# A change to a kernel

A Trainium2 kernel in raw Bass. Each change is traced through the code before it is run; then its result is given, and at the end why.

## The inputs

From the reference program:

~~~python
kernel_name = 'mk_hybrid_d1_jaxref_r8_1a0f43'
~~~

The reference program's inputs, by name, type and shape:

~~~text
L0_attn_a_x: float32 [2, 1024, 256]
L0_attn_a_Wq: float32 [256, 256]
L0_attn_a_Wk: float32 [256, 256]
L0_attn_a_Wv: float32 [256, 256]
L0_attn_a_Wo: float32 [256, 256]
L0_attn_b_attn_norm_w: float32 [256]
L0_attn_b_Wq: float32 [256, 256]
L0_attn_b_Wk: float32 [256, 256]
L0_attn_b_Wv: float32 [256, 256]
L0_attn_b_conv_q: float32 [256, 4]
L0_attn_b_conv_k: float32 [256, 4]
L0_attn_b_conv_v: float32 [256, 4]
L0_attn_b_Wbeta: float32 [32, 256]
L0_attn_b_out_norm_w: float32 [256]
L0_attn_b_Wout: float32 [256, 256]
L0_attn_b_mlp_norm_w: float32 [256]
L0_attn_b_Wgate: float32 [704, 256]
L0_attn_b_Wup: float32 [704, 256]
L0_attn_b_Wdown: float32 [256, 704]
L0_ffn_w_up_q: int32 [1024, 256]
L0_ffn_w_up_scale: float32 [1024, 4]
L0_ffn_b_up: float32 [1024]
L0_ffn_w_up_lora_a: float32 [256, 16]
L0_ffn_w_up_lora_b: float32 [16, 1024]
L0_ffn_w_down_q: int32 [256, 1024]
L0_ffn_w_down_scale: float32 [256, 16]
L0_ffn_b_down: float32 [256]
L0_ffn_w_down_lora_a: float32 [1024, 16]
L0_ffn_w_down_lora_b: float32 [16, 256]
~~~

## The kernel

This version passes the check below. Parts that the changes do not touch are left out, as marked.

~~~python
import concourse.bass as bass
from concourse import mybir
from contextlib import ExitStack
F32 = mybir.dt.float32
BF16 = mybir.dt.bfloat16
I32 = mybir.dt.int32
ACT = mybir.ActivationFunctionType
ALU = mybir.AluOpType
AX = mybir.AxisListType
B, T, D = 2, 1024, 256
H, DK = 32, 8
W = 128
NB = T // W
BT = B * W
KT = D // 128
HH = D // 128
HPH = H // HH
# ... lines 18 to 24 left out
C = 4
NC_ = W // C
VH = 2
VR = DK // VH
PAIRS_K = [(i, j) for j in range(C - 1) for i in range(j + 1, C)]
KV = DK + VR
PAIRS_Q = [(i, j) for i in range(C) for j in range(i + 1)]
NPK, NPQ = len(PAIRS_K), len(PAIRS_Q)
# ... lines 33 to 42 left out
VE = DK + 1
# ... lines 44 to 54 stand in the diff
    with ExitStack() as ctx:
        def sb(name, shape, dt=F32):
            return ctx.enter_context(nc.sbuf_tensor(name, shape, dt))
        def sem(name):
            return ctx.enter_context(nc.semaphore(name))
# ... lines 60 to 65 left out
        ident = sb("ident", [128, 128])
        ones = sb("ones", [128, 128])
# ... lines 68 to 73 stand in the diff
        eps = sb("eps", [128, 6])
        wqkv_a = sb("wqkv_a", [128, KT, 3 * D])
        wo_a = sb("wo_a", [128, KT, D])
# ... lines 77 to 88 left out
        tok = sb("tok", [128, B, D])
        feat = sb("feat", [128, KT, B, W])
        tok_c = sb("tok_c", [128, B, D])
# ... lines 92 to 95 left out
        rstd = sb("rstd", [128, B])
# ... lines 97 to 101 left out
        rstd_c = sb("rstd_c", [128, B])
# ... lines 103 to 107 left out
        z_c = sb("z_c", [128, B, D])
        hid = sb("hid", [128, FT, BT])
        hid_c = sb("hid_c", [128, HALF, BT])
# ... lines 111 to 124 stand in the diff
        tri_mask_f = probs[:, 0, 0:2 * W]
# ... lines 126 to 140 left out
        first = lane_buf[:].rearrange("p (c v i k) -> p c v i k", v=VR, i=C, k=DK + 1)
# ... lines 142 to 149 left out
        bank = [ctx.enter_context(nc.psum_tensor(f"bank{i}", [128, 512], F32)) for i in range(8)]
# ... lines 151 to 166 left out
        vstep = sem("vstep")
# ... lines 168 to 177 left out
        tok_ready = sem("tok_ready")
        turned = sem("turned")
        feat_ready = sem("feat_ready")
# ... lines 181 to 186 stand in the diff
        pieces_out = sem("pieces_out")
        stacks_in = [sem(f"stacks_in{r}") for r in range(RING)]
        pad_in = sem("pad_in")
        stack_init = sem("stack_init")
        sq_rstd = sem("sq_rstd")
        scores1 = sem("scores1")
        max_done = sem("max_done")
        mpieces_ready = sem("mpieces_ready")
        m_turned = sem("m_turned")
        m_copied = sem("m_copied")
        m_in = [sem(f"m_in{r}") for r in range(RING)]
# ... lines 198 to 239 left out
        y_ready = sem("y_ready")
        xy_ready = sem("xy_ready")
        var_c_ready = sem("var_c_ready")
        rstd_c_ready = sem("rstd_c_ready")
        tok_c_ready = sem("tok_c_ready")
# ... lines 245 to 259 left out
        N_UNITS = B * H // 2
# ... lines 261 to 289 left out
        def terms_of(engine, cs, steps=range(C)):
            qc = q_l[:].rearrange("p k (c i) -> p i c k", i=C)
            n_c = cs.stop - cs.start
            for i in steps:
                for v in range(VR):
                    engine.tensor_tensor(out_terms[:, v, :, i, 0:DK], state[:, cs, v, :, C], qc[:, i, cs, :], ALU.mult)
                last = engine.tensor_tensor(
                    out_terms[:, :, :, i, DK:DK + C],
                    mm_[:, i, :, cs].rearrange("p j (o c) -> p o c j", o=1).broadcast_to([128, VR, n_c, C]),
                    u_l[:, cs].rearrange("p c v j -> p v c j"), ALU.mult)
            return last
        def slot(n, g):
            return (n * NG + g) % RING
        def turns(n, g):
            return (n * NG + g) // RING + 1
        @block.sync
        def _(sp):
# ... lines 307 to 322 left out
                        "(h d) t -> d h t", d=DK)).then_inc(stacks_in[r], 16)
            def load_pad(n, r):
                sp.dma_start(k_stack[PADROW:PADROW + 1, r],
                             a["pad_row"][:, n * W:(n + 2) * W].rearrange("a (o t) -> a o t", o=1)
                             .broadcast_to([1, HPH, 2 * W])).then_inc(pad_in, 16)
            def next_stacks(n, g):
                sp.wait_ge(scores2, (n * NG + g - RING + 1) * UPG)
                load_stacks(n, g)
                if n == 1 and g < RING:
                    load_pad(1, slot(n, g))
            def pieces_to_dram(n):
                sp.wait_ge(piece3, n * 2 + 2)
# ... lines 335 to 342 left out
            def load_max(n, g):
                sp.wait_ge(m_copied, n * NG + g + 1)
                for j in range(3):
                    sp.dma_start(q_stack[MROW + j:MROW + j + 1, slot(n, g)], m_rows[j * HPH:(j + 1) * HPH, g % 2, :]
                                 ).then_inc(m_in[slot(n, g)], 16)
# ... lines 348 to 355 left out
            def to_lanes_dma(n, after_c):
# ... lines 357 to 366 left out
                for src, dst in ((lane_q, q_l), (lane_k, k_l)):
                    sp.dma_start(dst[:].rearrange("p k t -> p (k t)"),
                                 src.rearrange("b hh (h o d) t -> (b hh h) o (d t)", o=1, d=DK)
                                 .broadcast_to([B * H, VH, DK * W])).then_inc(lanes_in, 16)
                sp.dma_start(v_l[:].rearrange("p k t -> p (k t)"),
                             lane_v.rearrange("b hh (h v) t -> (b hh h) (v t)", v=VR)).then_inc(lanes_in, 16)
            def body(t, scan=True, following=True, front=True):
# ... lines 374 to 380 stand in the diff
                    next_stacks(t + 2, 0)
                if following:
# ... lines 383 to 395 stand in the diff
                if t + 3 < NB:
                    load_x(t + 3)
                if scan:
# ... lines 399 to 420 left out
            for g in range(RING):
                load_stacks(0, g)
# ... lines 423 to 430 stand in the diff
            body(NB - 2, front=False)
            body(NB - 1, following=False, front=False)
            sp.wait_ge(out_stored, 16 * NB + 16)
        @block.gpsimd
        def _(pool):
# ... lines 436 to 442 left out
            pool.memset(state[:, NC_], 0.0).then_inc(zeroed, 1)
            pool.sem_clear(gstep)
            steps = 0
            def done(ins):
                nonlocal steps
                steps += 1
                ins.then_inc(gstep, 1)
                pool.wait_ge(gstep, steps)
# ... lines 451 to 498 left out
        def _(act):
# ... lines 500 to 515 left out
            def done(ins):
                nonlocal steps
                steps += 1
                ins.then_inc(astep, 1)
                act.wait_ge(astep, steps)
# ... lines 521 to 529 left out
            def norm_a(n, k):
                act.wait_ge(vars_ready, n * 2 + k)
                rsqrt(rstd[:], mv[:, :, 1], lnv[:], 0, 1.0).then_inc(rstd_ready, 1)
            def turn_a(n, k):
                act.wait_ge(turned, n * 3 + k)
                act.copy(feat[:].rearrange("p k b t -> p (k b t)"), bank[0][:]).then_inc(feat_ready, 1)
            def turn_c(n, k):
                act.wait_ge(turned_c, n * 2 + k)
                act.copy(feat_c[:].rearrange("p k b t -> p (k b t)"), bank[7][:]).then_inc(feat_c_ready, 1)
            def hold(n):
# ... lines 540 to 542 left out
                act.copy(x2_c[:], x2[:]).then_inc(held, 1)
            def piece_first(n, s, after_p):
                act.wait_ge(qkv_done, n * 3 + s + 1)
                if after_p and s == 0:
# ... lines 547 to 556 stand in the diff
                    last = act.copy(v_ext[:, b, 1, :, 0:DK],
                                    bank[6][:, b * D:(b + 1) * D].rearrange("p (h d) -> p h d", d=DK))
# ... lines 559 to 564 stand in the diff
                act.activation(probs[:, u % 2], score_bank[u % 2][:], ACT.Exp,
                               scale=float(DK) ** -0.5).then_inc(exp_done, 1)
            def out_rows(n, g):
                act.wait_ge(pv_done, n * NG + g + 1)
                if g:
                    act.wait_ge(o_turned, n * NG + g)
                act.copy(o_rows, bank[5][:]).then_inc(o_copied, 1)
            def attention(n, after_c, front):
                for u in range(N_UNITS):
# ... lines 574 to 576 left out
                    if front:
                        if u == NEXT_AT["rstd"]:
                            norm_next(n + 1)
                        if u == NEXT_AT["turn"]:
                            turn_next(n + 1)
                        if u == NEXT_AT["queries"]:
# ... lines 583 to 601 stand in the diff
                norm_a(n, 1)
                turn_a(n, 2)
# ... lines 604 to 608 left out
            def norms_z(n):
                norm_a(n, 2)
                act.wait_ge(z_ready, n + 1)
# ... lines 612 to 617 stand in the diff
            def raw_of(n, s):
                act.wait_ge(projb_done, n * 4 + s + 2)
                for hh in range(HH):
                    last = act.copy(raw[:, s, hh, :, TAPS - 1:],
                                    bank[1 + s][:, hh * BT:(hh + 1) * BT].rearrange("p (b t) -> p b t", b=B))
                last.then_inc(raw_ready, 1)
            def silu_twice(n, s):
# ... lines 625 to 627 left out
                if s < 2:
                    act.wait_ge(silu_ready, n * 3 + s + 1)
                    act.activation(sqk[:, s], conv[:, s], ACT.Square).then_inc(sq_ready, 1)
            def l2_norms(n):
                for s in range(2):
# ... lines 633 to 635 left out
                    act.activation(sqk[:, s], sqk[:, s], ACT.Exp, scale=-0.5).then_inc(rn_ready, 1)
            def pairs_out(n):
                act.wait_ge(pairs_done, n + 1)
                act.copy(pair_l.rearrange("p a c -> p (a c)"), bank[3][:]).then_inc(pairs_copied, 1)
# ... lines 640 to 645 left out
            def y_norm(n):
                act.wait_ge(y_ready, n + 1)
# ... lines 648 to 653 stand in the diff
                if i >= 2:
                    act.wait_ge(act_ready, n * IT + i - 1)
                act.activation(gate[0:m, i % 2], bank[6 + i % 2][0:m, 0:BT], ACT.Silu).then_inc(gate_ready, 1)
            def norm_c(n):
                act.wait_ge(var_c_ready, n + 1)
                rsqrt(rstd_c[:], mv_c[:, :, 1], lnv_c[:], 0, 1.0).then_inc(rstd_c_ready, 1)
# ... lines 660 to 666 left out
            def body(t, scan=True, following=True, front=True):
# ... lines 668 to 670 left out
                if scan and not following:
                    hold(t)
                if following:
# ... lines 674 to 691 stand in the diff
                    silu_twice(n, 0)
                if scan:
# ... lines 694 to 713 left out
                act.sem_clear(astep)
# ... lines 715 to 740 stand in the diff
            steps = 0
            def mark(ins):
                nonlocal steps
                steps += 1
                ins.then_inc(vstep, 1)
                return steps
            def done(ins):
                dve.wait_ge(vstep, mark(ins))
# ... lines 749 to 766 left out
            def norm_next_vars(n):
                dve.wait_ge(x_loaded, n * 16 + 16)
# ... lines 769 to 781 stand in the diff
                dve.tensor_reduce(mx[:, g, 2 * v:2 * v + 2],
# ... lines 783 to 789 stand in the diff
                dve.wait_ge(vstep, before)
                if step == 1:
                    return mark(dve.scalar_tensor_tensor(out=nm, in0=mx[:, g], scalar=-1.0, in1=mpieces[:, g, 0],
# ... lines 793 to 795 left out
                dve.tensor_tensor(mpieces[:, g, 2], nm, mpieces[:, g, 1], ALU.subtract).then_inc(mpieces_ready, 1)
                return None
            def max_pieces(n, g):
                before = None
                for step in range(4):
                    before = max_piece(n, g, step, before)
# ... lines 802 to 816 left out
            def first_apply(n):
                subtract_scale(x1, tok, mv, rstd, rstd_ready, n * 2 + 1).then_inc(tok_ready, 1)
            def second_residual(n, after_c):
                dve.wait_ge(ffn_done, n + 1)
                dve.wait_ge(x1b_ready, n + 1)
                if after_c:
                    dve.wait_ge(held, n)
                done(dve.tensor_tensor(flat(x2), bank[3][:], flat(x1), ALU.add))
                dve.nop().then_inc(x_used, 1)
# ... lines 826 to 836 stand in the diff
# ... lines 837 to 861 left out
            def products(n, hh):
# ... lines 863 to 866 left out
                at = 0
# ... lines 868 to 898 left out
            def til_column(n, j):
                m = C - 1 - j
                at = PAIRS_K.index((j + 1, j))
# ... lines 902 to 910 left out
            def between(n, at, before, front):
                if at in PIECES_AT:
                    dn, g, step = PIECES_AT[at]
                    if front or not dn:
                        before = max_piece(n + dn, g, step, before)
                if at in MAX_AT:
                    dn, u = MAX_AT[at]
                    if front or not dn:
                        max_unit(n + dn, u)
                if at in OUT_AT:
                    out_scale(n, OUT_AT[at])
                what = FRONT_AT.get(at) if front else None
                if what == "vars":
# ... lines 924 to 935 stand in the diff
# ... lines 936 to 939 left out
                for c in range(lo, hi):
                    at = mark(dve.tensor_tensor(
# ... lines 942 to 946 left out
                    dve.wait_ge(vstep, at)
                    at = mark(dve.tensor_reduce(u_l[:, c], first[:, c], AX.X, ALU.add))
# ... lines 949 to 951 left out
                    at = mark(dve.tensor_tensor(
# ... lines 953 to 957 left out
                    dve.wait_ge(vstep, at)
                    at = mark(dve.tensor_reduce(state[:, c + 1, :, :, C], state[:, c], AX.X, ALU.add))
                    if following:
                        other = between(n + 1, 4 * c + 3, other, front)
                    dve.wait_ge(vstep, at)
# ... lines 963 to 965 left out
# ... lines 966 to 976 stand in the diff
                dve.wait_ge(oss_done, n + 1)
                for hh in range(HH):
                    last = dve.scalar_tensor_tensor(out=o_n[:, hh].rearrange("p b t -> p (b t)"),
                                                    in0=o_t[:, hh].rearrange("p b t -> p (b t)"), scalar=-1.0,
                                                    in1=rs_o[:], op0=ALU.mult, op1=ALU.mult)
                last.then_inc(on_ready, 1)
            def y_of(n):
# ... lines 984 to 995 stand in the diff
                if i == HALF:
                    dve.wait_ge(mlp_half, n + 1)
                dve.tensor_tensor(hid_c[0:m, i % HALF], bank[6 + i % 2][0:m, BT:2 * BT], gate[0:m, i % 2],
                                  ALU.mult).then_inc(act_ready, 1)
# ... lines 1000 to 1006 left out
            def third_apply(n):
                subtract_scale(z_c, tok_c, mv_c, rstd_c, rstd_c_ready, n * 2 + 2).then_inc(tok_c_ready, 1)
# ... lines 1009 to 1014 left out
            def body(t, has_scan=True, following=True, front=True):
# ... lines 1016 to 1020 left out
                else:
                    other = None
# ... lines 1023 to 1035 stand in the diff
                if following:
                    first_residual(n)
                if has_scan:
                    scan(t, CUTS[1], CUTS[2], False, False)
                if following:
# ... lines 1041 to 1070 stand in the diff
                    act_of(t, 3)
                if has_scan:
# ... lines 1073 to 1092 left out
                dve.sem_clear(vstep)
            dve.nop().then_inc(x_used, 1)
# ... lines 1095 to 1104 stand in the diff
            dve.tensor_scalar(q_stack[:], q_stack[:], stack_cols[:, 0:1], None, ALU.add).then_inc(stack_init, 1)
            done(dve.memset(k_stack[:], 0.0))
# ... lines 1107 to 1114 left out
            dve.scalar_tensor_tensor(out=w_dn[:].rearrange("p k n -> p (k n)"), in0=q_dn, scalar=-7.5,
                                     in1=s_dn, op0=ALU.add, op1=ALU.mult).then_inc(dequantised, 1)
# ... lines 1117 to 1126 left out
            for k in range(KT):
# ... lines 1128 to 1137 stand in the diff
                body(t)
            body(NB - 2, front=False)
            body(NB - 1, following=False, front=False)
        @block.tensor
        def _(pe):
            f = feat[:].rearrange("p k b t -> p k (b t)")
            fc = feat_c[:].rearrange("p k b t -> p k (b t)")
            def turn(src, dst_bank):
                for k in range(KT):
                    for b in range(B):
                        at = (k * B + b) * W
                        last = pe.transpose(dst_bank[:, at:at + W], src[:, b, k * 128:(k + 1) * 128], ident[:])
                return last
            def turn_a(n, k):
                pe.wait_ge(tok_ready, n * 3 + k)
                turn(tok, bank[0]).then_inc(turned, 1)
                pe.wait_ge(feat_ready, n * 3 + k)
# ... lines 1155 to 1166 left out
            def to_tokens_c(w, tiles, final):
                for b in range(B):
                    for k, m in tiles:
                        last = pe.matmul(bank[5][:, b * D:(b + 1) * D], hid_c[0:m, k % HALF, b * W:(b + 1) * W],
                                         w[0:m, k, :], start=(b == 0 and k == 0), stop=(k == final),
                                         skip_group_check=True)
                return last
            def queries_keys(n, s):
                if s == 0:
                    pe.wait_ge(feat_next, n + 1)
                for hh in range(HH):
                    for k in range(KT):
                        last = pe.matmul(bank[6 + s][:, hh * BT:(hh + 1) * BT],
# ... lines 1180 to 1185 stand in the diff
                                     wqkv_a[:, k, 2 * D:3 * D], start=(k == 0), stop=(k == KT - 1))
                if b == B - 1:
                    last.then_inc(qkv_done, 1)
            def scores_max(n, u):
                g, v = divmod(u, UPG)
                r = slot(n, g)
                if v == 0:
                    pe.wait_ge(stacks_in[r], turns(n, g) * 16 * STACK_DMAS)
                    if n == 0:
# ... lines 1195 to 1201 stand in the diff
                pb = bank[1 + u % 2][:, 0:2 * SPAN]
                edges = pb.rearrange("p (h k) -> p h k", h=2)
                for e in range(2):
                    pe.matmul(edges[:, :, e * W:e * W + SUB], identb[:],
                              edge_mask[:, e * SUB:(e + 1) * SUB].rearrange("p (o s) -> p o s", o=1)
                              .broadcast_to([128, 2, SUB]), start=(e == 0), stop=False, skip_group_check=True)
                for hp in range(2):
                    for s in range(W // SUB):
                        last = pe.matmul(pb[s * SUB:(s + 1) * SUB, hp * SPAN:(hp + 1) * SPAN],
                                         q_stack[:, r, 2 * v + hp, s * SUB:(s + 1) * SUB],
                                         k_stack[:, r, 2 * v + hp, s * SUB:s * SUB + SPAN],
                                         start=False, stop=True, skip_group_check=True)
                last.then_inc(scores1, 1)
            def turn_max(n, g):
# ... lines 1216 to 1223 stand in the diff
                g, v = divmod(u, UPG)
                r = slot(n, g)
                if u == 0 and n:
                    pe.wait_ge(pairs_copied, n)
                if v == 0:
                    pe.wait_ge(m_in[r], turns(n, g) * 48)
                if u >= 2 or n:
                    pe.wait_ge(exp_done, n * N_UNITS + u - 1)
# ... lines 1232 to 1234 left out
                for hp in range(2):
                    for kb in range(2):
                        at = (hp * 2 + kb) * W
                        last = pe.matmul(pb[:, at:at + W], k_stack[:, r, 2 * v + hp, kb * W:(kb + 1) * W],
                                         q_stack[:, r, 2 * v + hp, :], start=False, stop=True,
                                         skip_group_check=True)
# ... lines 1241 to 1255 left out
            def turn_out(n, g):
                pe.wait_ge(o_copied, n * NG + g + 1)
                if g:
                    pe.wait_ge(o_scaled, n * NG + g)
                for j in range(4):
# ... lines 1261 to 1267 stand in the diff
                    if dn == 0 or dn == 1 and front:
                        scores_max(n + dn, v)
                    if u < N_UNITS:
                        scores(n, u)
                    if front:
                        if u == NEXT_AT["turn"]:
                            turn_next(n + 1)
                        if u == NEXT_AT["queries"]:
# ... lines 1276 to 1288 stand in the diff
                        values(n, u - 1)
# ... lines 1290 to 1301 stand in the diff
                    pe.wait_ge(max_done, (n + 1) * N_UNITS + 2 * UPG)
                to_tokens(bank[1], f, wo_a, [(k, 128) for k in range(KT)]).then_inc(wo_done, 1)
# ... lines 1304 to 1306 left out
            def ffn_up(n, lo, hi, front):
# ... lines 1308 to 1310 left out
                for i in range(lo, hi):
                    if i >= 2:
                        pe.wait_ge(hid_ready, n * FT + i - 1)
                    for k in range(KT):
                        last = pe.matmul(bank[1 + i % 2][:, 0:BT], w_up[:, k, i * 128:(i + 1) * 128],
                                         f[:, k], start=(k == 0), stop=(k == KT - 1))
                    last.then_inc(hid_done, 1)
# ... lines 1318 to 1331 stand in the diff
                                             wqkv_b[:, k, s * D + hh * 128:s * D + (hh + 1) * 128],
                                             f[:, k], start=(k == 0), stop=(k == KT - 1))
                    last.then_inc(projb_done, 1)
            def square_sums(n):
                for s in range(2):
                    pe.wait_ge(raw_ready, n * 3 + s + 1)
                    pe.wait_ge(sq_ready, n * 2 + s + 1)
                    pe.matmul(bank[1 + s][:], head_sum[:], sqk[:, s], start=True, stop=True).then_inc(ss_done, 1)
# ... lines 1340 to 1348 left out
            def output_sums(n, front):
# ... lines 1350 to 1356 stand in the diff
                last.then_inc(oss_done, 1)
            def output_product(n):
                pe.wait_ge(on_ready, n + 1)
                pe.wait_ge(ors_ready, n + 1)
                to_tokens(bank[6], o_n.rearrange("p k b t -> p k (b t)"), wout_b,
                          [(k, 128) for k in range(KT)]).then_inc(wout_done, 1)
            def gate_up(n, i):
                m = inner[i][1]
                if i == 0:
                    pe.wait_ge(feat_c_ready, n * 2 + 1)
                    pe.wait_ge(y_ready, n + 1)
# ... lines 1368 to 1398 left out
            def body(t, scan=True, following=True, front=True):
                n = t + 1
                if following:
                    attention(n, scan, front)
# ... lines 1403 to 1415 stand in the diff
                        gate_up(t, i)
# ... lines 1417 to 1429 left out
            pe.wait_ge(early_in, 16 * (len(early) + 1))
# ... lines 1431 to 1437 stand in the diff
            pe.wait_ge(lora_in, 64)
            for k in range(KT):
# ... lines 1440 to 1446 left out
            pe.wait_ge(lora_added, FT // 2)
# ... lines 1448 to 1457 stand in the diff
            body(NB - 2, front=False)
            body(NB - 1, following=False, front=False)
# ... lines 1460 to 1519 left out
~~~

## The check

Each version is built for the chip and then run in the instruction-level simulator with its race detector on. The run must end, and the outputs must be finite and agree with the reference within bounds. A version can fail by a data race, a semaphore race, a deadlock, NaN or inf, wrong values, a read of memory that it has not written, or a refusal by the build. The simulator fills memory that was never written with NaN and refuses most reads of bytes that still belong to an earlier tile.

## Change 1, to the kernel above

~~~diff
--- before.py
+++ after.py
@@ -44,11 +44,11 @@
 RING = 3
 STEP = 3
 AHEAD = 3
-PASS1 = [(0, s) for s in range(8)] + [(0, s) for s in range(12, 20)] + [(1, s) for s in range(20, 32)]
-LEFT = 4
+PASS1 = [(0, s) for s in range(15, 23)] + [(1, s) for s in range(24, 32)]
+DONE_EARLY = 3
 HOLD_AT = 10
-NEXT_AT = {"rstd": 3, "turn": 6, "queries": 8, "keys": 9, "second": 12}
-MAX_TURN_AT = {2: 11, 3: 21}
+NEXT_AT = {"rstd": 3, "turn": 6, "queries": 8, "keys": 9, "second": 11, "third": 13}
+TURN_AT = 23
 UPG = HPH // 2
 NG = B * HH
 def layer_program(nc, a):
@@ -68,6 +68,7 @@
         head_sum = sb("head_sum", [128, 128])
         to_lanes = sb("to_lanes", [128, B * HH, 128])
         identb = sb("identb", [128, 128], BF16)
+        nidentb = sb("nidentb", [128, 128], BF16)
         edge_mask = sb("edge_mask", [128, 2 * SUB], BF16)
         tri_mask = sb("tri_mask", [128, 2 * W], BF16)
         stack_cols = sb("stack_cols", [128, 2])
@@ -111,14 +112,13 @@
         sqk = sb("sqk", [128, 2, HH * BT])
         conv = sb("conv", [128, 3, HH * BT])
         pieces = conv[:].bitcast(BF16).rearrange("p s (a t) -> p (s a) t", a=2).rearrange("p (s j) t -> p s j t", s=2)
-        rest = sqk
         x_next = hid[:, 0:B, :]
         tok_next = sqk[:, 0].rearrange("p (b d) -> p b d", b=B)
         q_stack = sb("q_stack", [128, RING, HPH, W], BF16)
         k_stack = sb("k_stack", [128, RING, HPH, 2 * W], BF16)
         v_ext = sb("v_ext", [128, B, 2, H, VE])
         mx = sb("mx", [128, NG, HPH])
-        nmx = sb("nmx", [128, NG, HPH])
+        nmx = sb("nmx", [128, HPH])
         mpieces = sb("mpieces", [128, NG, 3, HPH], BF16)
         m_rows = sb("m_rows", [3 * HPH, 2, W], BF16)
         probs = sb("probs", [128, 2, 2 * 2 * W])
@@ -181,6 +181,8 @@
         qkv_done = sem("qkv_done")
         piece1 = sem("piece1")
         rest1 = sem("rest1")
+        rest2 = sem("rest2")
+        nident_ready = sem("nident_ready")
         piece2 = sem("piece2")
         piece3 = sem("piece3")
         v_done = sem("v_done")
@@ -374,7 +376,6 @@
                 n = t + 1
                 if following:
                     next_stacks(n, 3)
-                    load_max(n, 2)
                 if front:
                     pieces_to_dram(t + 2)
                     sp.wait_ge(pieces_out, (t + 2) * 144 + 144)
@@ -383,13 +384,14 @@
                     load_max(n, 3)
                 if front:
                     next_stacks(t + 2, 1)
+                    next_stacks(t + 2, 2)
                     load_max(t + 2, 0)
-                    next_stacks(t + 2, 2)
                     load_max(t + 2, 1)
                 if scan:
                     outputs_out(t)
                     outputs_in(t)
                 if front:
+                    load_max(t + 2, 2)
                     load_residual(t + 2)
                 if following:
                     to_lanes_dma(n, scan)
@@ -423,8 +425,8 @@
                 load_pad(0, g)
             sp.wait_ge(tok_next_ready, 1)
             load_x(1)
-            load_max(0, 0)
-            load_max(0, 1)
+            for g in range(DONE_EARLY):
+                load_max(0, g)
             body(-1, scan=False)
             for t in range(NB - 2):
                 body(t)
@@ -547,10 +549,12 @@
                     act.wait_ge(lanes_out, (n - 1) * 96)
                     act.wait_ge(prod_ready, (n - 1) * HH)
                 act.copy(pieces[:, s, 0], bank[6 + s][:]).then_inc(piece1, 1)
-            def piece_second(n):
-                for s in range(2):
-                    act.wait_ge(rest1, n * 2 + s + 1)
-                    act.copy(pieces[:, s, 1], rest[:, s]).then_inc(piece2, 1)
+            def piece_second(n, s):
+                act.wait_ge(rest1, n * 2 + s + 1)
+                act.copy(pieces[:, s, 1], bank[6 + s][:]).then_inc(piece2, 1)
+            def piece_third(n, s):
+                act.wait_ge(rest2, n * 2 + s + 1)
+                act.copy(pieces[:, s, 2], bank[6 + s][:]).then_inc(piece3, 1)
             def values_out(n):
                 act.wait_ge(qkv_done, n * 3 + 3)
                 for b in range(B):
@@ -559,6 +563,8 @@
                 last.then_inc(v_done, 1)
             def max_rows(n, g):
                 act.wait_ge(m_turned, n * NG + g + 1)
+                if n * NG + g >= 2:
+                    act.wait_ge(m_in[slot(n, g - 2)], turns(n, g - 2) * 48)
                 act.copy(m_rows[:, g % 2], max_bank[0:3 * HPH, 0:W]).then_inc(m_copied, 1)
             def exp_of(n, u):
                 act.wait_ge(scores2, n * N_UNITS + u + 1)
@@ -583,19 +589,20 @@
                             piece_first(n + 1, 0, after_c)
                         if u == NEXT_AT["keys"]:
                             piece_first(n + 1, 1, after_c)
-                        if u == NEXT_AT["second"]:
-                            piece_second(n + 1)
-                    for g in (2, 3):
-                        if u == MAX_TURN_AT[g] + 1:
-                            max_rows(n, g)
+                        for s in range(2):
+                            if u == NEXT_AT["second"] + s:
+                                piece_second(n + 1, s)
+                            if u == NEXT_AT["third"] + s:
+                                piece_third(n + 1, s)
+                    if u == TURN_AT + 1:
+                        max_rows(n, 3)
                     if u and u % UPG == 0:
                         out_rows(n, u // UPG - 1)
-                if front:
-                    max_rows(n + 1, 0)
                 out_rows(n, NG - 1)
                 done(act.copy(v_ext[:, :, 0, :, 0:DK], v_ext[:, :, 1, :, 0:DK]))
                 turn_a(n, 1)
                 if front:
+                    max_rows(n + 1, 0)
                     values_out(n + 1)
                     max_rows(n + 1, 1)
             def ffn_start(n):
@@ -612,6 +619,10 @@
                 for b in range(B):
                     done(act.activation(sq[:], z[:, b], ACT.Square, accum_out=lnv[:, b:b + 1]))
                 rsqrt(rstd[:], lnv[:], lnt[:], 1, 1.0 / D).then_inc(sq_rstd, 1)
+                act.wait_ge(sq_rstd, n + 1)
+                for b in range(B):
+                    last = act.activation(tok[:, b], z[:, b], ACT.Copy, scale=rstd[:, b:b + 1])
+                last.then_inc(tok_ready, 1)
             def beta_exp_of(n):
                 act.wait_ge(projb_done, n * 4 + 1)
                 act.activation(beta_l[:], bank[4][:, 0:W], ACT.Exp, scale=-1.0).then_inc(beta_exp, 1)
@@ -648,6 +659,10 @@
                 for b in range(B):
                     done(act.activation(sq[:], z_c[:, b], ACT.Square, accum_out=lnv_c[:, b:b + 1]))
                 rsqrt(rstd_c[:], lnv_c[:], lnt_c[:], 1, 1.0 / D).then_inc(rstd_c_ready, 1)
+                act.wait_ge(rstd_c_ready, n * 2 + 1)
+                for b in range(B):
+                    last = act.activation(tok_c[:, b], z_c[:, b], ACT.Copy, scale=rstd_c[:, b:b + 1])
+                last.then_inc(tok_c_ready, 1)
             def gate_of(n, i):
                 m = inner[i][1]
                 act.wait_ge(gu_done, n * IT + i + 1)
@@ -674,18 +689,20 @@
                     attention(n, scan, front)
                     ffn_start(n)
                     ffn(n, 0, FT)
+                if following:
+                    norms_z(n)
+                    turn_a(n, 3)
+                    beta_exp_of(n)
+                    raw_of(n, 0)
+                    raw_of(n, 1)
+                if front:
+                    max_rows(t + 2, 2)
+                if following:
+                    raw_of(n, 2)
                 if scan:
                     output_squares(t)
                     output_rstd(t)
-                if following:
-                    norms_z(n)
-                    turn_a(n, 3)
-                    beta_exp_of(n)
-                if scan:
                     y_norm(t)
-                if following:
-                    for s in range(3):
-                        raw_of(n, s)
                 if scan:
                     turn_c(t, 1)
                 if following:
@@ -715,26 +732,27 @@
             act.wait_ge(early_in, 16 * (len(early) + 1))
             norm_next(0)
             turn_next(0)
-            piece_first(0, 0, False)
-            piece_first(0, 1, False)
+            for s in range(2):
+                piece_first(0, s, False)
+            for s in range(2):
+                piece_second(0, s)
+            for s in range(2):
+                piece_third(0, s)
             act.wait_ge(zeroed, 6)
             values_out(0)
-            piece_second(0)
             act.wait_ge(weights_in, 16 * (len(plain) + IT))
-            max_rows(0, 0)
-            max_rows(0, 1)
+            for g in range(DONE_EARLY):
+                max_rows(0, g)
             act.sem_clear(astep)
             body(-1, scan=False)
             for t in range(NB - 2):
                 body(t)
             body(NB - 2, front=False)
             body(NB - 1, following=False, front=False)
-        MAX_AT = {4 * AHEAD + STEP * s + STEP - 1: (dn, (2 * UPG + at) % N_UNITS) for at, (dn, s) in enumerate(PASS1)}
-        PIECES_AT = {4 * AHEAD + STEP * s + k: (dn, g, k) for dn, g, s in ((0, 2, 8), (0, 3, 20), (1, 0, 28))
-                     for k in range(4)}
+        MAX_AT = {4 * AHEAD + STEP * s + STEP - 1: (dn, (DONE_EARLY * UPG + at) % N_UNITS) for at, (dn, s) in enumerate(PASS1)}
+        PIECES_AT = {4 * AHEAD + STEP * 23 + k: (0, 3, k) for k in range(4)}
         OUT_AT = {4 * AHEAD + STEP * s + 1: g for g, s in enumerate((11, 19, 27))}
-        FRONT_AT = {4 * AHEAD + STEP * s: what for s, what in ((1, "vars"), (3, "apply"), (9, "queries"), (10, "keys"),
-                                                               (13, "second"))}
+        FRONT_AT = {4 * AHEAD + STEP * s: what for s, what in ((1, "vars"), (3, "apply"))}
         CUTS = (4 * AHEAD + STEP * N_UNITS) // 4, 28, 29, NC_
         @block.vector
         def _(dve):
@@ -769,13 +787,6 @@
                 variance(x_next, stats, mv, vars_next)
             def norm_next_apply(n):
                 subtract_scale(x_next, tok_next, mv, rstd, rstd_next, n + 1).then_inc(tok_next_ready, 1)
-            def rest_first(n, s):
-                dve.wait_ge(piece1, n * 2 + s + 1)
-                dve.tensor_tensor(rest[:, s], bank[6 + s][:], pieces[:, s, 0], ALU.subtract).then_inc(rest1, 1)
-            def rests_second(n):
-                for s in range(2):
-                    dve.wait_ge(piece2, n * 2 + s + 1)
-                    dve.tensor_tensor(pieces[:, s, 2], rest[:, s], pieces[:, s, 1], ALU.subtract).then_inc(piece3, 1)
             def max_unit(n, u):
                 g, v = divmod(u, UPG)
                 dve.wait_ge(scores1, n * N_UNITS + u + 1)
@@ -783,7 +794,7 @@
                                   bank[1 + u % 2][:, 0:2 * SPAN].rearrange("p (h k) -> p h k", h=2),
                                   AX.X, ALU.max).then_inc(max_done, 1)
             def max_piece(n, g, step, before):
-                nm = nmx[:, g]
+                nm = nmx[:]
                 if step == 0:
                     dve.wait_ge(max_done, n * N_UNITS + (g + 1) * UPG)
                     return mark(dve.tensor_scalar(mpieces[:, g, 0], mx[:, g], -1.0, None, ALU.mult))
@@ -826,11 +837,6 @@
                 variance(x2, stats, mv, vars_ready)
             def z_of(n):
                 subtract_scale(x2, z, mv, rstd, rstd_ready, n * 2 + 2).then_inc(z_ready, 1)
-            def z_tok(n):
-                dve.wait_ge(sq_rstd, n + 1)
-                for b in range(B):
-                    last = dve.tensor_scalar(tok[:, b], z[:, b], rstd[:, b:b + 1], None, ALU.mult)
-                last.then_inc(tok_ready, 1)
             def convolve(n, s, front):
                 dve.wait_ge(raw_ready, n * 3 + s + 1)
                 if front and s == 0:
@@ -924,12 +930,6 @@
                     norm_next_vars(n + 1)
                 if what == "apply":
                     norm_next_apply(n + 1)
-                if what == "queries":
-                    rest_first(n + 1, 0)
-                if what == "keys":
-                    rest_first(n + 1, 1)
-                if what == "second":
-                    rests_second(n + 1)
                 return before
             def scan(n, lo, hi, following, front):
                 kc = k_l[:].rearrange("p k (c i) -> p c k i", i=C)
@@ -966,11 +966,13 @@
             def reduce_terms(half):
                 cs = slice(half * NC_ // 2, (half + 1) * NC_ // 2)
                 return dve.tensor_reduce(o_l[:, :, cs], out_terms, AX.X, ALU.add)
-            def half_outputs(n):
+            def first_outputs(n):
                 dve.wait_ge(terms_ready, n + 1)
                 dve.wait_ge(pairs_kept, n + 1)
                 done(reduce_terms(0))
-                done(terms_of(dve, slice(NC_ // 2, NC_)))
+                return mark(terms_of(dve, slice(NC_ // 2, NC_)))
+            def second_outputs(terms):
+                dve.wait_ge(vstep, terms)
                 reduce_terms(1).then_inc(o_ready, 1)
             def output_norm(n):
                 dve.wait_ge(ors_ready, n + 1)
@@ -984,12 +986,6 @@
                 dve.wait_ge(wout_done, n + 1)
                 dve.wait_ge(held, n + 1)
                 dve.tensor_tensor(flat(z_c), bank[6][:], flat(z_c), ALU.add).then_inc(y_ready, 1)
-            def y_tok(n):
-                dve.wait_ge(rstd_c_ready, n * 2 + 1)
-                dve.wait_ge(y_ready, n + 1)
-                for b in range(B):
-                    last = dve.tensor_scalar(tok_c[:, b], z_c[:, b], rstd_c[:, b:b + 1], None, ALU.mult)
-                last.then_inc(tok_c_ready, 1)
             def act_of(n, i):
                 m = inner[i][1]
                 dve.wait_ge(gate_ready, n * IT + i + 1)
@@ -1023,13 +1019,16 @@
                     for at in range(4 * AHEAD, 4 * CUTS[0]):
                         other = between(n, at, other, front)
                 if front:
-                    for u in range(2 * UPG - LEFT, 2 * UPG):
+                    max_pieces(t + 2, 0)
+                    for u in range(UPG, UPG + 4):
                         max_unit(t + 2, u)
                 if following:
                     out_scale(n, 3)
                     dve.wait_ge(o_scaled, n * 4 + 4)
                     dve.nop().then_inc(tok_ready, 1)
                 if front:
+                    for u in range(UPG + 4, 2 * UPG):
+                        max_unit(t + 2, u)
                     max_pieces(t + 2, 1)
                 if has_scan:
                     scan(t, CUTS[0], CUTS[1], False, False)
@@ -1041,30 +1040,34 @@
                     first_apply(n)
                 if has_scan:
                     scan(t, CUTS[2], CUTS[3], False, False)
+                    terms = first_outputs(t)
+                if following:
+                    second_residual(n, has_scan)
+                if front:
+                    max_unit(t + 2, 2 * UPG)
+                    max_unit(t + 2, 2 * UPG + 1)
+                if following:
+                    z_of(n)
+                if front:
+                    for u in range(2 * UPG + 2, 3 * UPG):
+                        max_unit(t + 2, u)
                 if has_scan:
-                    half_outputs(t)
-                if following:
-                    second_residual(n, has_scan)
-                if has_scan:
-                    output_norm(t)
-                if following:
-                    z_of(n)
-                if has_scan:
-                    y_of(t)
-                if following:
-                    z_tok(n)
+                    second_outputs(terms)
+                if front:
+                    max_pieces(t + 2, 2)
+                if following:
                     beta_of(n)
-                if has_scan:
-                    y_tok(t)
                 if following:
                     convolve(n, 0, front)
                     convolve(n, 1, front)
                 if has_scan:
-                    act_of(t, 0)
+                    output_norm(t)
                 if following:
                     convolve(n, 2, front)
                     keep_taps()
                 if has_scan:
+                    y_of(t)
+                    act_of(t, 0)
                     act_of(t, 1)
                     act_of(t, 2)
                 if has_scan:
@@ -1095,10 +1098,8 @@
             dve.nop().then_inc(out_stored, 16)
             dve.wait_ge(early_in, 16 * (len(early) + 1))
             norm_next_vars(0)
+            dve.tensor_scalar(nidentb[:], ident[:], -1.0, None, ALU.mult).then_inc(nident_ready, 1)
             norm_next_apply(0)
-            rest_first(0, 0)
-            rest_first(0, 1)
-            rests_second(0)
             dve.wait_ge(zeroed, 6)
             dve.wait_ge(consts_in, 16 * len(consts))
             dve.wait_ge(pad_out, 16 * 3 * HH)
@@ -1128,10 +1129,10 @@
                 for w, i in ((wqkv_b[:, k], 0), (wbeta[:, k], 0), (wout_b[:, k], 1), (wgu[:, k], 2)):
                     last = dve.tensor_scalar(w, w, norm_w[:, i, k:k + 1], None, ALU.mult)
             last.then_inc(weights_scaled, 1)
-            for u in range(2 * UPG):
-                max_unit(0, u)
-            max_pieces(0, 0)
-            max_pieces(0, 1)
+            for g in range(DONE_EARLY):
+                for u in range(g * UPG, (g + 1) * UPG):
+                    max_unit(0, u)
+                max_pieces(0, g)
             dve.sem_clear(vstep)
             body(-1, has_scan=False)
             for t in range(NB - 2):
@@ -1180,6 +1181,10 @@
                                          wqkv_a[:, k, s * D + hh * 128:s * D + (hh + 1) * 128],
                                          fc[:, k], start=(k == 0), stop=(k == KT - 1))
                 last.then_inc(qkv_done, 1)
+            def leave_out(n, s, j, piece, rest):
+                pe.wait_ge(piece, n * 2 + s + 1)
+                pe.matmul(bank[6 + s][:], nidentb[:], pieces[:, s, j], start=False, stop=True,
+                          skip_group_check=True).then_inc(rest, 1)
             def values_in(n, b):
                 for k in range(KT):
                     last = pe.matmul(bank[6][:, b * D:(b + 1) * D], feat_c[:, k, b, :],
@@ -1195,7 +1200,7 @@
                         pe.wait_ge(pad_in, 16 * RING)
                     elif n == 1 and g < RING:
                         pe.wait_ge(pad_in, 16 * (RING + g + 1))
-                    if g == 2 and n:
+                    if g == DONE_EARLY and n:
                         pe.wait_ge(rn_ready, n * 2)
                 if n or u >= 2:
                     pe.wait_ge(max_done, n * N_UNITS + u - 1)
@@ -1216,8 +1221,8 @@
                 pe.wait_ge(mpieces_ready, n * NG + g + 1)
                 if n or g:
                     pe.wait_ge(m_copied, n * NG + g)
-                if g == 2 and n + 1 < NB:
-                    pe.wait_ge(rest1, n * 2 + 4)
+                if g == DONE_EARLY and n + 1 < NB:
+                    pe.wait_ge(piece3, n * 2 + 4)
                 pe.transpose(max_bank[0:3 * HPH, 0:W], mpieces[:, g].rearrange("p j h -> p (j h)"),
                              identb[:]).then_inc(m_turned, 1)
             def scores(n, u):
@@ -1261,7 +1266,7 @@
                     last = pe.transpose(bank[0][:, j * W:(j + 1) * W], o_rows[:, j * W:(j + 1) * W], ident[:])
                 last.then_inc(o_turned, 1)
             def attention(n, after_c, front):
-                first = {s: (dn, (2 * UPG + at) % N_UNITS) for at, (dn, s) in enumerate(PASS1)}
+                first = {s: (dn, (DONE_EARLY * UPG + at) % N_UNITS) for at, (dn, s) in enumerate(PASS1)}
                 pe.wait_ge(v_done, n + 1)
                 for u in range(N_UNITS + 1):
                     dn, v = first.get(u, (2, 0))
@@ -1276,13 +1281,13 @@
                             queries_keys(n + 1, 0)
                         if u == NEXT_AT["keys"]:
                             queries_keys(n + 1, 1)
-                    for g in (2, 3):
-                        if u == MAX_TURN_AT[g]:
-                            turn_max(n, g)
-                    if u == N_UNITS and front:
-                        turn_max(n + 1, 0)
-                        scores_max(n + 1, 2 * UPG - LEFT)
-                        scores_max(n + 1, 2 * UPG - LEFT + 1)
+                        for s in range(2):
+                            if u == NEXT_AT["second"] - 1 + s:
+                                leave_out(n + 1, s, 0, piece1, rest1)
+                            if u == NEXT_AT["third"] - 1 + s:
+                                leave_out(n + 1, s, 1, piece2, rest2)
+                    if u == TURN_AT:
+                        turn_max(n, 3)
                     if u == 1 and n > 1:
                         pe.wait_ge(out_ready, n - 1)
                     if u:
@@ -1290,12 +1295,18 @@
                     if u > UPG and u % UPG == 2:
                         turn_out(n, u // UPG - 1)
                 if front:
-                    for v in range(2 * UPG - LEFT + 2, 2 * UPG):
+                    for v in range(UPG, UPG + 4):
                         scores_max(n + 1, v)
                 turn_out(n, NG - 1)
+                if front:
+                    for v in range(UPG + 4, UPG + 6):
+                        scores_max(n + 1, v)
                 pe.wait_ge(tok_ready, n * 3 + 1)
                 turn(tok, bank[0]).then_inc(turned, 1)
                 if front:
+                    for v in range(UPG + 6, 2 * UPG):
+                        scores_max(n + 1, v)
+                    turn_max(n + 1, 0)
                     values_in(n + 1, 0)
                 pe.wait_ge(feat_ready, n * 3 + 1)
                 if front:
@@ -1318,14 +1329,18 @@
             def ffn_down(n):
                 pe.wait_ge(hid_ready, n * FT + FT)
                 to_tokens(bank[3], hid, w_dn, [(k, 128) for k in range(FT)]).then_inc(ffn_done, 1)
-            def beta_in(n):
+            def beta_in(n, front):
+                if front:
+                    pe.wait_ge(max_done, (n + 1) * N_UNITS + DONE_EARLY * UPG)
                 for b in range(B):
                     for k in range(KT):
                         last = pe.matmul(bank[4][b * H * VH:(b + 1) * H * VH, 0:W], wbeta[:, k, :], feat[:, k, b, :],
                                          start=(k == 0), stop=(k == KT - 1))
                 last.then_inc(projb_done, 1)
-            def delta_in(n):
+            def delta_in(n, front):
                 for s in range(3):
+                    if s == 2 and front:
+                        turn_max(n + 1, 2)
                     for hh in range(HH):
                         for k in range(KT):
                             last = pe.matmul(bank[1 + s][:, hh * BT:(hh + 1) * BT],
@@ -1350,7 +1365,7 @@
                 pe.wait_ge(osq_ready, n + 1)
                 if front:
                     pe.wait_ge(v_done, n + 3)
-                    pe.wait_ge(m_copied, (n + 2) * NG + 2)
+                    pe.wait_ge(m_copied, (n + 2) * NG + DONE_EARLY)
                 for hh in range(HH):
                     last = pe.matmul(bank[6][:, 0:BT], ones[:], o_n[:, hh].rearrange("p b t -> p (b t)"),
                                      start=(hh == 0), stop=(hh == HH - 1))
@@ -1403,13 +1418,16 @@
                     ffn_up(n, 0, HALF, front)
                     ffn_up(n, HALF, FT, front)
                     ffn_down(n)
+                if front:
+                    for v in range(2 * UPG, DONE_EARLY * UPG):
+                        scores_max(t + 2, v)
+                if following:
+                    turn_a(n, 3)
+                    beta_in(n, front)
+                    delta_in(n, front)
                 if scan:
                     output_sums(t, front)
                     output_product(t)
-                if following:
-                    turn_a(n, 3)
-                    beta_in(n)
-                    delta_in(n)
                 if scan:
                     turn_c(t, 1)
                     for i in range(IT):
@@ -1431,7 +1449,12 @@
             turn_next(0)
             queries_keys(0, 0)
             queries_keys(0, 1)
-            pe.wait_ge(rest1, 2)
+            pe.wait_ge(nident_ready, 1)
+            for s in range(2):
+                leave_out(0, s, 0, piece1, rest1)
+            for s in range(2):
+                leave_out(0, s, 1, piece2, rest2)
+            pe.wait_ge(piece3, 2)
             values_in(0, 0)
             values_in(0, 1)
             pe.wait_ge(v_done, 1)
@@ -1448,10 +1471,10 @@
             pe.wait_ge(weights_scaled, 1)
             pe.wait_ge(consts_cast, 1)
             pe.wait_ge(stack_init, 2)
-            for u in range(2 * UPG):
+            for u in range(DONE_EARLY * UPG):
                 scores_max(0, u)
-            turn_max(0, 0)
-            turn_max(0, 1)
+            for g in range(DONE_EARLY):
+                turn_max(0, g)
             body(-1, scan=False)
             for t in range(NB - 2):
                 body(t)
~~~

### Trace

1. Hunks in order.
 - Constants: PASS1 shrinks to 8 + 8 units. DONE_EARLY=3, NEXT_AT gains "third", and TURN_AT=23.
 - New SBUF `nidentb`, [128,128] BF16. `rest` goes, and `nmx` becomes one [128, HPH] buffer.
 - New semaphores `rest2` and `nident_ready`.
 - SP: the `load_max` and `next_stacks` order moves, and three groups load at the start.
 - ACT: `piece_second` and `piece_third` copy from bank[6+s]. `max_rows` waits on `m_in`. `tok` and `tok_c` scaling moves in from DVE.
 - DVE: `rest_first`, `rests_second`, `z_tok` and `y_tok` go. `half_outputs` splits, and max work for group 2 moves into the body.
 - PE: `leave_out` subtracts a piece in banks 6 and 7. The waits on `rest1` become `piece3`, and `scores_max`, `turn_max`, `beta_in`, `delta_in` and `output_sums` are re-timed.

2. PASS1 indices. UPG = HPH//2 = 8 and N_UNITS = 2*32//2 = 32. The first 8 entries give (24+at)%32 = 24..31 with dn=0 (group 3). Entries 8..15 give 0..7 with dn=1 (group 0). Groups 1 and 2 of the next block are issued by the PE as UPG..UPG+3, UPG+4..UPG+5, UPG+6..15, then 16..23. DVE runs 8..11, 12..15, 16, 17, 18..23. All 32 units appear once and in the same order on both engines. At the start, 0..23 run on both. Counts close.

3. `nidentb`. DVE writes it from `ident` after the `early_in` wait and increments `nident_ready`. PE has `pe.wait_ge(nident_ready, 1)` before the first `leave_out`. The value -1 on the diagonal is exact in BF16. Both matmul operands are BF16 in SBUF, the output is 512 fp32 columns, one bank. Legal.

4. Order of the residual chain. PE `queries_keys` increments `qkv_done`; ACT `piece_first` waits `qkv_done`, copies bank[6+s] to `pieces[:, s, 0]` and increments `piece1`. PE waits `piece1` and writes bank[6+s], incrementing `rest1`. ACT waits `rest1`, copies piece 1, increments `piece2`. PE writes again, increments `rest2`, and ACT copies piece 2 and increments `piece3`. For n=0, s=0 the values are 1,1,1,1,1; for s=1 they are 2 throughout. Each bank access by one engine waits on the other, so no PSUM collision is seen. In the steady state PE does `leave_out` at u=10,11 and 12,13, and ACT copies at u=11,12 and 13,14. The waits point backwards.

5. Does `leave_out` add to the projection? It uses `start=False` over all of bank[6+s], so each element is added only where its written-bit is set. The bank was filled by
 `for hh in range(HH): for k in range(KT): ... bank[6 + s][:, hh * BT:(hh + 1) * BT] ... start=(k == 0)`.
 HH=2, BT=256, KT=2. By hand:
 - hh=0, k=0: start; the bank's bits clear, columns 0..255 are written and their bits set.
 - hh=0, k=1: columns 0..255 accumulate.
 - hh=1, k=0: start again. The Trainium skill's PSUM page says that such a matmul clears the bits of the whole 2 KiB bank over the quadrants written, keeping the data. All of 0..511 are cleared; only 256..511 are set.
 - hh=1, k=1: columns 256..511 accumulate.
 After `qkv_done`, columns 0..255 hold the right sums with their bits clear. All 128 partitions are written, so every quadrant is affected.

6. Does anything set those bits before `leave_out`? ACT's `piece_first` only reads the bank, and the same page says that ScalarE and VectorE writes do not change the bits anyway. At the start `queries_keys(0, 1)` writes bank 7, not bank 6, and for s=1 the same two-half sequence leaves bank 7 alike. Nothing printed between `queries_keys` and `leave_out` writes columns 0..255 of these banks with PE. `skip_group_check=True` only silences a group check; it does not restore bits.

7. Consequence for columns 0..255, x being the projection and p0 its BF16 rounding. The first `leave_out` overwrites: bank = -p0 rather than x-p0, and sets the bits. `piece_second` stores p1 = -p0, exact in BF16. The second `leave_out` now adds: -p0 - p1 = -p0 + p0 = 0. `piece_third` stores 0. The three pieces sum to p0 - p0 + 0 = 0. For columns 256..511 the pieces are right. So the hh=0 half of the heads get queries (s=0) and keys (s=1) that sum to zero, in every block.

8. Do the pieces reach the output? `pieces_to_dram(n)` waits `piece3` at n*2+2, and `load_stacks` brings the stacks into `q_stack` and `k_stack`, which `scores` and `scores_max` multiply. The exact row layout lies in left-out lines, but STACK rows carry products of pieces, and the former DVE residuals `bank - piece` were true residuals. With wrong second and third pieces the scores of half the heads are corrupted, about to zero if all products are present. The values v are untouched, and the softmax stays finite while its weights go wrong.

9. Remaining waits. `max_rows` waits on `m_in[slot(n, g-2)]`: for n=0, g=2 this is slot 0, turns 1, value 48, which SP's `load_max(0, 0)` meets after `m_copied` ≥ 1. For g=0, n=1: slot(1,-2) = 2%3 = 2, turns 1, 48, from `load_max(0, 2)`. For g=3, n=0: slot 1, 48. No cycle.

10. Body order. SP issues `load_max(t+2, 0)` and `(t+2, 1)` before `outputs_out(t)`, so ACT's `max_rows(t+2, 2)` can pass before `output_squares(t)`. DVE runs `second_outputs` before `max_pieces(t+2, 2)`; PE's `turn_max(n+1, 2)` in `delta_in` needs `mpieces_ready`, and SP's `load_max(t+2, 2)` follows. Each wait has an earlier producer in the printed lines.

11. `tok_ready` now has increments from DVE (n*3+1, +2) and ACT (+3). ACT's comes after `z_ready`, itself after `first_apply`. The next DVE increment follows `out_scale(n+1, 3)`; PE passed `turn_a(n, 3)` before that. The increments are ordered. `tok_c_ready` gets ACT's before DVE's `third_apply`, which waits `rstd_c_ready` n*2+2, downstream of the first turn.

12. `nmx` sharing. Step 1 of a later group writes `nm` after waiting on the later step 0's `vstep` mark. The VectorE queue is strict FIFO and step 0 stands behind the previous step 3, so no printed overlap stands out. `first_outputs` returns a mark, and `second_outputs` waits on it before reducing. Closed.

13. Weighing. Steps 5 to 7 are certain on every schedule: the written-bits of columns 0..255 are clear when `leave_out` accumulates. No race, cycle or illegal operand was met earlier, and the corrupted pieces are finite. The forecast is a run that ends with finite outputs that disagree with the reference.

Verdict before the run: it gives wrong values (chance of passing: 5 in 100).

### Result

The version deadlocked.

~~~text
DeadlockException: Deadlock detected!
simulate(): machine quiescent with 18 timeline(s) still parked — deadlock:
  core 0 I-1376: parked on SemWait { wait: SyncWait { sync_type: semaphore, id: 151, ant_name: Some("scores2"), wait_mode: sem_ge_imm, wait_value: Some(25), wait_reg: None }, receive_overhead_ns: 8 }
  core 0 I-195: parked on SemWait { wait: SyncWait { sync_type: semaphore, id: 147, ant_name: Some("m_copied"), wait_mode: sem_ge_imm, wait_value: Some(4), wait_reg: None }, receive_overhead_ns: 0 }
  core 0 I-3501: parked on SemWait { wait: SyncWait { sync_type: semaphore, id: 143, ant_name: Some("scores1"), wait_mode: sem_ge_imm, wait_value: Some(34), wait_reg: None }, receive_overhead_ns: 7 }
[cut]
~~~

## Trying a fix

The printed part of the message (the rest is cut) fits one cycle in block 0. `scores2` 25 is ACT's `exp_of(0, 24)`; `m_copied` 4 is SP's `load_max(0, 3)`; `scores1` 34 is DVE's `max_unit(1, 1)`. PE's `scores(0, 24)` needs `m_in[0]` at 96, hence `load_max(0, 3)`, hence `max_rows(0, 3)`. `TURN_AT = 23` puts that copy at u=24, likely behind `exp_of(0, 24)` in left-out lines, which needs `scores(0, 24)`. The copy must precede that exponential; ACT can take it at u=23, after PE's `scores(0, 23)` and `turn_max(0, 3)`, leaving DVE's piece schedule alone. Steps 5 to 7 also hold: the second `start` in `queries_keys` clears the first half's bits before `leave_out`. One `start` per bank mends that.

~~~diff
--- before.py
+++ after.py
@@ -595,5 +595,5 @@
                             if u == NEXT_AT["third"] + s:
                                 piece_third(n + 1, s)
-                    if u == TURN_AT + 1:
+                    if u == TURN_AT:
                         max_rows(n, 3)
                     if u and u % UPG == 0:
@@ -1180,5 +1180,6 @@
                         last = pe.matmul(bank[6 + s][:, hh * BT:(hh + 1) * BT],
                                          wqkv_a[:, k, s * D + hh * 128:s * D + (hh + 1) * 128],
-                                         fc[:, k], start=(k == 0), stop=(k == KT - 1))
+                                         fc[:, k], start=(hh == 0 and k == 0), stop=(k == KT - 1),
+                                         skip_group_check=True)
                 last.then_inc(qkv_done, 1)
             def leave_out(n, s, j, piece, rest):
~~~

At u=23 ACT waits only for `turn_max(n, 3)`, which PE issues before `scores(n, 24)`; DVE's pieces for group 3 need only unit 31, issued at u=22. The cycle opens in every block. With one `start`, the second half overwrites on clear bits and sets them, so `leave_out` subtracts in all 512 columns. Left-out waits, the reordered tail of `body` and a race among the moved accesses remain risks, since the run stopped in block 0. A pass is more likely than not. Chance of passing: 72 in 100.

The patched version failed with a semaphore race.

~~~text
SemaphoreRace: SP (I-212) increments semaphore 140:pad_in from 64 to 80 and is not ordered after PE (I-8548)'s wait for it >= 64, which can be met by SP (I-193) (incremented it to 64) and also by this update: on hardware the wait may pass after either.
~~~

### A second try, on top of the first

The deadlock is gone; a race that it hid shows. The message gives no verdict on the PSUM repair. `pad_in` holds 48 after block 0's three pads; block 1's add 16 each. PE's wait for 64 is in `scores_max(1, 0)`, which the change's PASS1 puts at u=24. SP takes the pad of group 1, 64 to 80, once `scores2` is 24, that is after `scores(0, 23)` and before that wait. Nor does SP wait for the pad that made 64. The same slip follows: `next_stacks(1, 2)` adds 80 to 96 at `scores2` 32, while PE's wait for 80 now stands after the unit loop. One cure is that SP sees all earlier pads landed before each new one. A wait on `pad_in` in `next_stacks` mends both and keeps the new order.

~~~diff
--- before.py
+++ after.py
@@ -332,4 +332,5 @@
                 load_stacks(n, g)
                 if n == 1 and g < RING:
+                    sp.wait_ge(pad_in, 16 * (RING + g))
                     load_pad(1, slot(n, g))
             def pieces_to_dram(n):
~~~

SP waits for 48, 64 and 80 before the increments to 64, 80 and 96, so each increment comes after all those that PE's previous wait counted. The pads that SP waits for are already issued and need nothing more from another engine, so no cycle arises. The count ends at 96 and PE's waits keep their values. What remains is a further race or a wrong value in the moved work that this report hid; a pass is somewhat likelier than not. Chance of passing: 66 in 100.

The patched version passed the check.

The patched version passed; it was not run on a chip. The added SP wait cures the `pad_in` race: each new pad is now issued after the earlier ones have landed. Block 1's pad transfers can no longer be in flight together. A semaphore per slot, as `stacks_in` has, would instead keep one pad's increments out of the count for another, without ordering the transfers. The first try placed `exp_of` in left-out lines, and its parked wait bears that out. Its sentence that at u=23 ACT waits only for `turn_max(n, 3)` was not exact: `max_rows(n, 3)` also waits on `m_in[slot(n, 1)]`, which `load_max(n, 1)` fills, and SP issues that load before `load_max(n, 3)`. No run tested the `start` edit alone.

## Why change 1 failed

For the deadlock the rule is program order: a copy that feeds a group must precede its own engine's wait on that group's first unit. It comes from the code and the message. Before the change `MAX_TURN_AT[3] + 1` put the copy at u = 22, ahead of unit 24. The debugging page of the Trainium skill lists unsatisfiable semaphore waits as a hang, so a chip would hang too.

For `pad_in` the rule is that an increment which a wait did not count must be ordered after that wait, or after the increments that it counted. The Trainium skill's DMA page gives the reason: with two DMAs in flight on one semaphore, the later one's early completions can fill the count before the earlier one's data has landed. Before the change PE waited for 64 at unit step 20 and for 80 at step 28, ahead of `scores(0, 23)` and `scores(0, 31)`, which let SP add the next pad. Moving group 0 to steps 24 to 31 and group 1 behind the loop removed that protection.

The trace in hindsight. Step 9 went wrong. It checked only the new `m_in` wait inside `max_rows`, wrote "No cycle", and never placed `if u == TURN_AT + 1:` against the unit that needs its result. Step 1 listed `TURN_AT=23` and no later step used it. Setting 23 + 1 = 24 beside `divmod(24, 8)` = (3, 0) would have raised the cycle; the left-out loop lines only had to put `exp_of` first. Step 10's "Each wait has an earlier producer in the printed lines" was false for the same reason: ACT's wait for `scores2` 25 in `exp_of(0, 24)` depends on a copy that ACT itself makes later.

Step 2 closed the unit counts but not the places of the units. The waits on `pad_in` moved with them, while SP's gates in `next_stacks` stayed; no step compared the two. Step 13's "No race, cycle or illegal operand was met earlier" rested on these gaps, and its forecast of "a run that ends with finite outputs" was false.

Steps 5 to 7 stand by the PSUM page. No run shows their effect: the first run stopped before any comparison, and the patched version has `start=(hh == 0 and k == 0)`, so it lacks that fault.

To carry over. When a change moves a copy that feeds a later group's rows, write the loop index of the copy next to the first unit that waits for it, on both engines. A copy placed after its own engine's wait on that unit deadlocks. When units move, also write each moved wait on a shared semaphore next to the gate that lets the next increment go.
